# A change to a kernel

A Trainium2 kernel in raw Bass. Each change is traced through the code before it is run; then its result is given, and at the end why.

## The inputs

The reference program's inputs, by name, type and shape:

~~~text
L0_attn_x: float32 [8, 1024, 256]
L0_attn_w_qkv: float32 [768, 256]
L0_attn_w_proj: float32 [256, 256]
L0_attn_b_proj: float32 [256]
L0_ffn_gate_w: float32 [16, 256]
L0_ffn_gate_b: float32 [16]
L0_ffn_We1: float32 [16, 256, 128]
L0_ffn_be1: float32 [16, 128]
L0_ffn_We2: float32 [16, 128, 256]
L0_ffn_be2: float32 [16, 256]
L0_ffn_We3: float32 [16, 256, 128]
L0_ffn_be3: float32 [16, 128]
L0_ffn_ws1: float32 [256, 256]
L0_ffn_bs1: float32 [256]
L0_ffn_ws2: float32 [256, 256]
L0_ffn_bs2: float32 [256]
L0_ffn_ws3: float32 [256, 256]
L0_ffn_bs3: float32 [256]
~~~

## The kernel

This version passes the check below. Parts that the changes do not touch are left out, as marked.

~~~python
from contextlib import ExitStack
import numpy as np
import concourse.bass as bass
from concourse import mybir
FP32, BF16 = mybir.dt.float32, mybir.dt.bfloat16
I32, U32 = mybir.dt.int32, mybir.dt.uint32
ALU, ACT, AX = mybir.AluOpType, mybir.ActivationFunctionType, mybir.AxisListType
P = 128
BATCHES, SEQ, C = 8, 1024, 256
TOKENS = BATCHES * SEQ
NT = SEQ // P
KC = C // P
E, GROUPS, INTER = 16, 4, 128
PER_GROUP = E // GROUPS
SHARED = 2 * INTER
HALF = SEQ // 2
HEADS, HD = 16, 16
# ... lines 18 to 24 stand in the diff
SPARE_TILES = TILES - 2 * TOKENS // P
XG_ROWS = SPARE + SPARE_TILES * P
TQ = P * 2
BE13, BE2 = 0, E * 2 * INTER
BS2 = BE2 + E * C
BPROJ = BS2 + C
NBIAS = BPROJ + C
LOOPED = (6, 142)
class Names:
    pass
class At:
    def __init__(self, k, q=0, n=4):
        self.k, self.q, self.n = k, q, n
    def __add__(self, d):
        return At(self.k + d, self.q, self.n)
    def times(self, m, d=0):
        if isinstance(self.q, int):
            return m * (self.n * self.q + self.k) + d
        return self.q * (m * self.n) + (m * self.k + d)
    def slot(self, n):
        return self.k % n
    def turn(self, n, m, d=0):
        if isinstance(self.q, int):
            return m * ((self.n * self.q + self.k) // n) + d
        return self.q * (m * (self.n // n)) + (m * (self.k // n) + d)
def wait(eng, sem, count):
    if not isinstance(count, int) or count > 0:
        eng.wait_ge(sem, count)
def apart(eng, passed):
    eng.sem_inc(passed, 1)
class Chain:
    def __init__(self, eng, sem, base=0, passed=None):
        self.eng, self.sem, self.base, self.n, self.passed = eng, sem, base, 0, passed
    def did(self, ins):
        self.n += 1
        ins.then_inc(self.sem, 1)
    def settle(self):
        self.eng.wait_ge(self.sem, self.base + self.n)
        if self.passed is not None:
            apart(self.eng, self.passed)
    def then(self, ins):
        self.did(ins)
        self.settle()
def allocate(nc, ctx):
    m = Names()
    def sb(name, shape, dt=FP32):
        return ctx.enter_context(nc.sbuf_tensor(name, shape, dt))
    m.xres = sb("xres", [P, BATCHES, NT, C])
    m.w13 = sb("w13", [P, E * KC * 2 * INTER])
    m.w2 = sb("w2", [P, E * C])
    m.bias_rows = sb("bias_rows", [P, NBIAS], BF16)
# ... lines 76 to 85 left out
    m.ones3 = sb("ones3", [P, P], BF16)
    m.ones_b = sb("ones_b", [P, P], BF16)
    m.before = sb("before", [P, P], BF16)
    m.rev = sb("rev", [P, E])
    m.earlier = sb("earlier", [P, GROUPS, GROUPS])
    m.region0 = sb("region0", [P, E])
    m.part = sb("part", [P, 1])
    m.tile_no = sb("tile_no", [P, 2])
# ... lines 94 to 96 left out
    m.pad = sb("pad", [P, ROW])
# ... lines 98 to 101 left out
    m.mv = sb("mv", [P, NT, 2])
    m.ve = sb("ve", [P, NT])
    m.rstd = sb("rstd", [P, NT])
    m.mr = sb("mr", [P, NT])
    m.nmr = sb("nmr", [P, NT])
    m.mx = sb("mx", [P, NT])
# ... lines 108 to 116 stand in the diff
    m.pr = sb("pr", [P, NT, E])
    m.sc = sb("sc", [P, NT, E])
    m.ms = sb("ms", [P, NT, E])
    m.e1 = sb("e1", [P, NT, E])
    m.ms2 = sb("ms2", [P, NT, E])
    m.pos = sb("pos", [P, NT, E])
    m.chosen = sb("chosen", [P, 2, NT, E])
# ... lines 124 to 135 left out
    m.weight = sb("weight", [P, 2, NT])
# ... lines 137 to 139 left out
    m.carry = sb("carry", [P, E])
# ... lines 141 to 146 left out
    m.past = sb("past", [P, 2, E])
    m.past_d = sb("past_d", [P, 2, E])
# ... lines 149 to 158 stand in the diff
    m.k_sb = sb("k_sb", [P, 2, C])
    m.v_sb = sb("v_sb", [P, 2, KC, P + 1])
# ... lines 161 to 165 left out
    m.bank = [ctx.enter_context(nc.psum_tensor(f"bank{i}", [P, 512], FP32)) for i in range(8)]
    m.xs = [m.rows[:, h * NT * ROW:(h + 1) * NT * ROW].rearrange("p (i r) -> p i r", i=NT) for h in range(2)]
    m.yl = m.rows[:, 0:2 * NT * C].rearrange("p (k n) -> p k n", k=2)
    m.yl2 = m.w13[:, 0:2 * NT * C].rearrange("p (k n) -> p k n", k=2)
    def part(at, n, width):
        return m.rows[:, at:at + n * width].rearrange("p (n w) -> p n w", n=n)
    m.rin = part(0, 4, ROW)
# ... lines 173 to 177 left out
    m.table = m.xnT[0:1, 0, 0:2 * TQ].bitcast(I32)
    m.gT = m.work[:, 0:2 * HALF].rearrange("p (m n) -> p m n", m=2)
    m.silu = m.work[:, 2 * HALF:4 * HALF].rearrange("p (m n) -> p m n", m=2)
    m.qT = m.work[:, :].rearrange("p (m n) -> p m n", m=2)
    return m
def setup_stage(nc, m, d, sem):
    m.passed = sem("waits_passed")
    made, loaded, split, bounced, zeroed = (sem(n) for n in (
# ... lines 186 to 192 left out
    with nc.Block() as block:
        @block.sync
        def _(sp):
            sp.dma_start(bias_f, d.biases.rearrange("(p f) -> p f", p=P)).then_inc(loaded, 16)
# ... lines 197 to 205 left out
            sp.dma_start(m.bias_rows[0:3, :], d.bias_parts).then_inc(placed, 16)
            sp.wait_ge(placed, 16)
        @block.vector
        def _(dve):
            ch = Chain(dve, chain_s)
            nc.vector.memset(m.bias_rows[:, :].bitcast(U32), 0).then_inc(zeroed, 1)
            dve.wait_ge(loaded, 16)
# ... lines 213 to 224 left out
        def _(pool):
# ... lines 226 to 246 left out
            ch.did(nc.gpsimd.affine_select(out=m.earlier[:], in_=m.earlier[:], compare_op=ALU.is_ge, fill=1.0,
                                           base=0, pattern=[[-1, GROUPS], [1, GROUPS]], channel_multiplier=0))
            hm = m.head_mask[:].rearrange("p (h d) -> p h d", d=HD)
            ch.did(nc.gpsimd.affine_select(out=hm, in_=hm, compare_op=ALU.is_ge, fill=0.0, base=0,
                                           pattern=[[-HD, CH], [0, HD]], channel_multiplier=1))
# ... lines 252 to 258 stand in the diff
            ch.did(nc.gpsimd.affine_select(out=m.head_of[:], in_=m.head_of[:], compare_op=ALU.is_ge, fill=0.0,
# ... lines 260 to 266 stand in the diff
    s.rstd_ready = sem(f"rstd_ready{layer}")
    s.xn_ready = sem(f"xn_ready{layer}")
# ... lines 269 to 271 left out
    s.shift_ready = sem(f"shift_ready{layer}")
# ... lines 273 to 285 left out
    s.pads_ready = sem(f"pads_ready{layer}")
    s.rows_ready = sem(f"rows_ready{layer}")
# ... lines 288 to 293 stand in the diff
        x_in, weights_in = sem("x_in"), sem("ffn_weights_in")
        later_in, spare_out = sem("later_weights_in"), sem("spare_out")
        loads = [(m.gate_w[:], d.gate_w), (m.gate_b[:], d.gate_b), (m.ws1[:], d.ws1), (m.ws3[:], d.ws3),
                 (m.ws2[:], d.ws2), (m.bs1[:], d.bs1), (m.bs3[:], d.bs3)]
    xT_ps, logits_ps, rank_ps = m.bank[0:2], m.bank[2], m.bank[3]
    h1_ps, h3_ps = m.bank[4:6], m.bank[6:8]
    y_ps = [h1_ps[0], h3_ps[0]]
    logits = logits_ps[:, 0:NT * E].rearrange("p (i e) -> p i e", e=E)
    ranks = rank_ps[:, 0:(NT + 1) * E].rearrange("p (i e) -> p i e", e=E)
    def batches(eng, body):
        body(At(0, n=2))
        body(At(1, n=2))
        with eng.Fori(1, BATCHES // 2 - 1) as q:
            body(At(0, q, n=2))
            body(At(1, q, n=2))
        body(At(BATCHES - 2, n=2))
        body(At(BATCHES - 1, n=2))
# ... lines 311 to 320 stand in the diff
                sp.dma_start(dst, src).then_inc(weights_in, 16)
            sp.wait_ge(x_in, 16)
            with sp.Fori(1, BATCHES) as b:
                sp.dma_start(m.xres[:, bass.ds(b, 1), :, :].rearrange("p b j c -> p (b j c)"),
                             xv[bass.ds(b, 1)].rearrange("b p n -> (b p) n")).then_inc(x_in, 16)
                sp.wait_ge(x_in, b * 16 + 16)
                apart(sp, m.passed)
            for dst, src in ((m.w13[:], d.w13), (m.w2[:], d.w2), (m.w_qkv[:], d.w_qkv), (m.w_proj[:], d.w_proj)):
                sp.dma_start(dst, src).then_inc(later_in, 16)
            for i in range(SPARE_TILES):
                sp.dma_start(d.xg[SPARE + i * P:SPARE + (i + 1) * P, :], m.pad[:]).then_inc(spare_out, 16)
# ... lines 332 to 337 stand in the diff
                wait(pe, s.xn_ready, b.times(1, 1))
                for n in range(4):
                    g, c = divmod(n, KC)
                    wait(pe, s.xT_copied, b.times(4, n - 1))
                    for j in range(4):
                        last = nc.tensor.transpose(xT_ps[n % 2][:, j * P:(j + 1) * P],
                                                   m.xs[b.slot(2)][:, 4 * g + j, c * P:(c + 1) * P], m.ident[:])
                    last.then_inc(s.xT_ready, 1)
# ... lines 346 to 352 left out
            def up(b, u):
# ... lines 354 to 384 left out
            transpose(At(0, n=2))
            def body(b):
                gate(b)
# ... lines 388 to 395 stand in the diff
                down(b, 1)
            batches(pe, body)
            pe.wait_ge(s.table_ready, 1)
            for n in range(4):
                last = nc.tensor.matmul(xT_ps[0][:, n * P:(n + 1) * P], m.tabf[:, n:n + 1].to_broadcast([P, P]),
# ... lines 401 to 403 left out
        def _(act):
            def normalise(b):
                wait(act, s.rstd_ready, b.times(1, 1))
                for i in range(NT):
                    last = nc.scalar.activation(
                        m.xs[b.slot(2)][:, i, 0:C], m.xres[:, bass.ds(b.times(1), 1), i, :].rearrange("p b c -> p (b c)"),
                        ACT.Identity, bias=m.nmr[:, i:i + 1], scale=m.rstd[:, i:i + 1])
                last.then_inc(s.xn_ready, 1)
            def copy_xT(b):
                for n in range(4):
                    g, c = divmod(n, KC)
                    wait(act, s.xT_ready, b.times(4, n + 1))
                    nc.scalar.copy(m.xnT[:, c, g * HALF:(g + 1) * HALF], xT_ps[n % 2][:]).then_inc(s.xT_copied, 1)
            def silu(b, u):
                mi = u % 2
                wait(act, s.h1_ready, b.times(4, u + 1))
                nc.scalar.activation(m.silu[:, mi, :], h1_ps[mi][:], ACT.Silu,
                                     bias=m.bs1[:, mi:mi + 1]).then_inc(s.silu_ready, 1)
            def body(b):
                wait(act, s.shift_ready, b.times(1, 1))
# ... lines 424 to 432 stand in the diff
            if layer == 0:
                act.wait_ge(weights_in, 16 * len(loads))
            normalise(At(0, n=2))
            copy_xT(At(0, n=2))
            batches(act, body)
        @block.vector
        def _(dve):
            def stats(b):
                if layer == 0:
                    wait(dve, x_in, b.times(16, 16))
                apart(dve, m.passed)
                for i in range(NT):
                    last = nc.vector.bn_stats(
                        m.stat[:, i, :], m.xres[:, bass.ds(b.times(1), 1), i, :].rearrange("p b c -> p (b c)"))
                return last
            def aggregate():
                for i in range(NT):
                    last = nc.vector.bn_aggr(m.mv[:, i, :], m.stat[:, i, :])
                last.then_inc(s.stats_ready, 1)
            def gated(b, u):
                mi = u % 2
                wait(dve, s.h3_ready, b.times(4, u + 1))
                wait(dve, s.silu_ready, b.times(4, u + 1))
                nc.vector.scalar_tensor_tensor(m.gT[:, mi, :], h3_ps[mi][:], m.bs3[:, mi:mi + 1], m.silu[:, mi, :],
                                               ALU.add, ALU.mult).then_inc(s.gated_ready, 1)
            def add_shared(b, k):
                wait(dve, s.y_ready, b.times(4, k + 1))
# ... lines 460 to 478 stand in the diff
                ch.then(TT(m.lo[:], pairs[:, :, :, 0], pairs[:, :, :, 1], ALU.min))
                ch.did(TT(m.t1[:], m.hi[:, :, 0:1], m.hi[:, :, 1:2], ALU.max))
                ch.did(TT(m.mn[:], m.hi[:, :, 0:1], m.hi[:, :, 1:2], ALU.min))
                ch.then(TT(m.ml[:], m.lo[:, :, 0:1], m.lo[:, :, 1:2], ALU.max))
                ch.then(TT(m.t2[:], m.mn[:], m.ml[:], ALU.max))
                ch.then(TT(m.gs[:], m.t1[:], m.t2[:], ALU.add))
            def group_mask(b, ch):
# ... lines 486 to 490 left out
                ch.then(TT(m.eq[:], m.eq[:], earlier, ALU.mult))
                ch.then(TT(m.gt[:], m.gt[:], m.eq[:], ALU.add))
                ch.then(TR(m.rk[:], m.gt[:], AX.X, ALU.add))
                ch.then(nc.vector.tensor_scalar(m.cap[:], m.rk[:].rearrange("p i g -> p (i g)"), 1.5, -2e38,
                                                ALU.subtract, ALU.mult))
                ch.then(TT(m.ms[:].rearrange("p i (g u) -> p (i g) u", u=PER_GROUP),
# ... lines 497 to 513 stand in the diff
                for k in range(2):
                    last = TT(m.prod[:, k], m.chosen[:, k], m.pr[:], ALU.mult)
                ch.then(last)
                TR(m.weight[:].rearrange("p k i -> p (k i)"), flat, AX.X, ALU.add).then_inc(s.weights_ready, 1)
            def slots(b, ch):
# ... lines 519 to 521 left out
                TT(m.carry[:], m.carry[:], ranks[:, NT, :], ALU.add).then_inc(s.rank_read, 1)
# ... lines 523 to 525 left out
                ch.then(TR(m.slot_f[:].rearrange("p k i -> p (k i)"), m.prod[:].rearrange("p k i e -> p (k i) e"),
                           AX.X, ALU.add))
                nc.vector.tensor_copy(m.slots[:, b.slot(2)], m.slot_f[:]).then_inc(s.slots_ready, 1)
                wait(dve, s.rank_read, b.times(1, 1))
            def body(b):
                ch = Chain(dve, s.route_steps, b.times(ROUTE_STEPS, 1))
# ... lines 532 to 552 stand in the diff
                add_shared(b, 2)
                add_shared(b, 3)
                assert ch.n == ROUTE_STEPS, ch.n
            ch = Chain(dve, s.route_steps)
            if layer == 0:
                dve.wait_ge(weights_in, 16 * len(loads))
            nc.vector.tensor_copy(m.carry[:], m.region0[:])
            ch.then(stats(At(0, n=2)))
            aggregate()
# ... lines 562 to 568 stand in the diff
            ch.then(nc.vector.tensor_copy(m.nt[:], m.cs[:]))
            ch.did(nc.vector.tensor_scalar(m.delta[:], m.nt[:], float(-P), float(REGION), ALU.mult, ALU.add))
            a, b_, step = m.nt, m.inc_a, 1
            while step < E:
                ch.did(nc.vector.tensor_copy(b_[:, 0:step], a[:, 0:step]))
                ch.then(TT(b_[:, step:], a[:, step:], a[:, 0:E - step], ALU.add))
                a, b_, step = b_, (m.inc_b if b_ is m.inc_a else m.inc_a), 2 * step
            inc = a[:].rearrange("p (o e) -> p o e", o=1).to_broadcast([P, 2, E])
            no = m.tile_no[:].rearrange("p (j o) -> p j o", o=1).to_broadcast([P, 2, E])
            ch.then(TT(m.past[:], no, inc, ALU.is_ge))
# ... lines 579 to 591 stand in the diff
                wait(pool, s.stats_ready, b.times(1, 1))
                wait(pool, scattered[b.slot(2)], b.turn(2, 16 * 2 * NT))
                apart(pool, m.passed)
                ch.then(nc.gpsimd.tensor_scalar(m.ve[:], m.mv[:, :, 1], LN_EPS, None, ALU.add))
                ch.then(nc.gpsimd.tensor_tensor(m.rstd[:], m.ve[:], m.minus_half[:], ALU.pow))
                ch.then(nc.gpsimd.tensor_tensor(m.mr[:], m.mv[:, :, 0], m.rstd[:], ALU.mult))
# ... lines 598 to 615 stand in the diff
                    for i in range(NT):
                        nc.gpsimd.indirect_dma_start(
                            out=d.xg, out_offset=bass.IndirectOffsetOnAxis(ap=m.slots[:, b.slot(2), k, i:i + 1], axis=0),
                            in_=xs[:, i, :], in_offset=None).then_inc(scattered[b.slot(2)], 16)
            small = dict(allow_small_or_imprecise_dtypes=True)
# ... lines 621 to 634 stand in the diff
    s.rT_copied = sem(f"rT_copied{layer}")
    s.rh_ready = sem(f"rh_ready{layer}")
# ... lines 637 to 641 left out
    s.ry_scaled = sem(f"ry_scaled{layer}")
    s.rmeta_ready = sem(f"rmeta_ready{layer}")
    s.rmeta_steps = sem(f"rmeta_steps{layer}")
# ... lines 645 to 655 stand in the diff
            step(At(t))
    def real(t):
        return not isinstance(t.q, int) or 0 <= t.k < TILES
    with nc.Block() as block:
        @block.sync
        def _(sp):
            def load(t):
                wait(sp, s.rT_ready, t.times(1, -3))
                wait(sp, s.rmeta_ready, t.times(1, -3))
                apart(sp, m.passed)
                row = sp.value_load(m.table[0:1, bass.ds(t.times(1, TQ), 1)], min_val=0, max_val=XG_ROWS - P)
                sp.dma_start(m.rin[:, t.slot(4), :], d.xg[bass.ds(row, P), :]).then_inc(rows_in[t.slot(4)], 16)
# ... lines 668 to 673 stand in the diff
                    wait(pe, rows_in[a.slot(4)], a.turn(4, 16, 16))
                    wait(pe, s.rT_copied, a.times(1, -1))
                    for c in range(KC):
                        last = nc.tensor.transpose(rT_ps[a.slot(2)][:, c * P:(c + 1) * P],
# ... lines 678 to 692 stand in the diff
                    wait(pe, s.rgated_ready, g.times(1, 1))
                    wait(pe, s.rgT_copied, g.times(1, -1))
                    nc.tensor.transpose(gT_ps[g.slot(2)][:, 0:P], m.rg[:, g.slot(2), :],
# ... lines 696 to 710 stand in the diff
                a = t + 1
                if real(a):
                    wait(act, s.rT_ready, a.times(1, 1))
                    wait(act, s.rh_ready, a.times(1, -1))
                    nc.scalar.copy(m.rT[:, a.slot(2), :], rT_ps[a.slot(2)][:, 0:C]).then_inc(s.rT_copied, 1)
# ... lines 716 to 721 left out
                if real(g):
                    wait(act, s.rgT_ready, g.times(1, 1))
                    wait(act, s.ry_ready, g.times(1, -1))
                    nc.scalar.copy(m.rgT[:, g.slot(2), :], gT_ps[g.slot(2)][:, 0:P]).then_inc(s.rgT_copied, 1)
            steps(act, step)
# ... lines 727 to 738 stand in the diff
                    wait(dve, rows_out[y.slot(4)], y.turn(4, 16))
# ... lines 740 to 763 stand in the diff
                apart(pool, m.passed)
                nc.gpsimd.indirect_dma_start(
# ... lines 766 to 777 stand in the diff
    s = Names()
    s.routed_in = sem("routed_in")
    s.combined = sem("combined")
    s.a_stats_ready = sem("a_stats_ready")
    s.a_rstd_ready = sem("a_rstd_ready")
    s.a_xn_ready = sem("a_xn_ready")
# ... lines 784 to 798 left out
    s.a_rstd_steps = sem("a_rstd_steps")
    s.v_ones = sem("v_ones")
    xT_ps, kv_ps, ctx_ps, q_ps = (m.bank[2 * n:2 * n + 2] for n in range(4))
# ... lines 802 to 805 left out
        body(At(0, n=1))
# ... lines 807 to 809 left out
    def is_last(b):
        return isinstance(b.q, int) and b.k == BATCHES - 1
    with nc.Block() as block:
        @block.sync
        def _(sp):
            yv = d.yt.rearrange("(k b p j) c -> b p k (j c)", k=2, b=BATCHES, p=P)
            def load(b):
                wait(sp, s.combined, b.times(1))
                sp.dma_start(m.yl, yv[bass.ds(b.times(1), 1)].rearrange("b p k n -> (b p) k n")
                             ).then_inc(s.routed_in, 16)
            batches(sp, load)
        @block.tensor
        def _(pe):
            def transpose(b):
                wait(pe, s.a_xn_ready, b.times(1, 1))
                for n in range(4):
                    g, c = divmod(n, KC)
                    wait(pe, s.a_xT_copied, b.times(4, n - 1))
                    for j in range(4):
                        last = nc.tensor.transpose(xT_ps[n % 2][:, j * P:(j + 1) * P],
                                                   xn[:, 4 * g + j, c * P:(c + 1) * P], m.ident[:])
                    last.then_inc(s.a_xT_ready, 1)
# ... lines 832 to 894 left out
                        project(b, i - 2)
            transpose(At(0, n=1))
# ... lines 897 to 915 stand in the diff
                    nc.scalar.activation(m.k_sb[:, i % 2, :], kv_ps[i % 2][:, 0:C], ACT.Relu)
# ... lines 917 to 936 stand in the diff
        def _(dve):
            STEPS = 2 + 2 * NT
            TT = nc.vector.tensor_tensor
            def combine(b, ch):
                x = m.xres[:, bass.ds(b.times(1), 1), :, :].rearrange("p b i c -> p (b i c)")
                wait(dve, s.routed_in, b.times(16, 16))
                ch.then(TT(x, x, m.yl[:, 0, :], ALU.add))
                TT(x, x, m.yl[:, 1, :], ALU.add).then_inc(s.combined, 1)
                wait(dve, s.combined, b.times(1, 1))
                apart(dve, m.passed)
                for i in range(NT):
                    last = nc.vector.bn_stats(
# ... lines 949 to 954 stand in the diff
                last.then_inc(s.a_stats_ready, 1)
            def mixer(b):
                wait(dve, s.ctx_ready, b.times(NT, NT))
                for c in range(KC):
                    TT(m.mix[:, c, 0:P], ctx_ps[c][:, 0:P], m.head_mask[:], ALU.mult)
                    last = nc.vector.tensor_scalar(m.mix[:, c, P:W], m.head_of[:], ctx_ps[c][:, P:P + 1], None,
                                                   ALU.mult)
                last.then_inc(s.mixer_ready, 1)
            def scale(b, i, ch):
# ... lines 964 to 968 left out
                TT(m.o_sb[:, i % 2, :].rearrange("p (c h d) -> p c h d", c=KC, h=CH),
                   o[:, :, 0:P].rearrange("p c (h d) -> p c h d", h=CH),
                   m.z[:, i % 2].rearrange("p c (h o) -> p c h o", o=1).to_broadcast([P, KC, CH, HD]),
                   ALU.mult).then_inc(s.out_scaled, 1)
            def add(b, i):
                wait(dve, s.proj_ready, b.times(NT, i + 1))
                x = m.xres[:, bass.ds(b.times(1), 1), i, :].rearrange("p b c -> p (b c)")
                TT(x, x, proj_ps[i % 2][:, 0:C], ALU.add).then_inc(s.proj_added, 1)
# ... lines 977 to 986 stand in the diff
                    if i >= 2:
                        add(b, i - 2)
            batches(dve, body)
        @block.gpsimd
        def _(pool):
# ... lines 992 to 997 stand in the diff
                ch.then(nc.gpsimd.tensor_tensor(m.mr[:], m.mv[:, :, 0], m.rstd[:], ALU.mult))
                nc.gpsimd.tensor_scalar(m.nmr[:], m.mr[:], -1.0, None, ALU.mult).then_inc(s.a_rstd_ready, 1)
            batches(pool, rstd)
def final_stage(nc, m, d, sem):
# ... lines 1002 to 1005 left out
        body(At(0, n=2))
        body(At(1, n=2))
# ... lines 1008 to 1010 left out
    with nc.Block() as block:
        @block.sync
        def _(sp):
            yv = d.yt.rearrange("(k b p j) c -> b p k (j c)", k=2, b=BATCHES, p=P)
            def load(b):
                wait(sp, added, b.times(1, -1))
                sp.dma_start(buf[b.slot(2)], yv[bass.ds(b.times(1), 1)].rearrange("b p k n -> (b p) k n")
                             ).then_inc(routed_in[b.slot(2)], 16)
            batches(sp, load)
        @block.vector
        def _(dve):
            def body(b):
                x = m.xres[:, bass.ds(b.times(1), 1), :, :].rearrange("p b i c -> p (b i c)")
                y = buf[b.slot(2)]
                wait(dve, routed_in[b.slot(2)], b.turn(2, 16, 16))
                Chain(dve, steps_s, b.times(1)).then(nc.vector.tensor_tensor(x, x, y[:, 0, :], ALU.add))
                nc.vector.tensor_tensor(x, x, y[:, 1, :], ALU.add).then_inc(added, 1)
            batches(dve, body)
        @block.scalar
        def _(act):
            ov = d.out.rearrange("b (p j) c -> b p (j c)", p=P)
            def store(b):
                wait(act, added, b.times(1, 1))
                act.dma_start(ov[bass.ds(b.times(1), 1)].rearrange("b p n -> (b p) n"),
                              m.xres[:, bass.ds(b.times(1), 1), :, :].rearrange("p b i c -> p (b i c)")
                              ).then_inc(stored, 16)
            batches(act, store)
            act.wait_ge(stored, 16 * BATCHES)
def build(nc, drams):
# ... lines 1040 to 1043 left out
    d.w13 = drams["w13"]
    d.w2 = drams["w2"]
# ... lines 1046 to 1054 left out
    d.xg = nc.dram_tensor("expert_rows", (XG_ROWS, ROW), FP32, kind="Internal").ap()
# ... lines 1056 to 1059 left out
        def sem(name):
            return ctx.enter_context(nc.semaphore(name))
# ... lines 1062 to 1068 left out
def kernel(**inputs):
# ... lines 1070 to 1073 left out
    def chunks(w):
        return w.reshape(-1, P, w.shape[1]).transpose(1, 0, 2)
    w13 = np.concatenate([a[f + "We1"], a[f + "We3"]], axis=2)
    be13 = np.concatenate([a[f + "be1"], a[f + "be3"]], axis=1)
    laid = {
# ... lines 1079 to 1085 stand in the diff
        "ws2": chunks(a[f + "ws2"]),
        "bs1": a[f + "bs1"].reshape(KC, P).T,
        "bs3": a[f + "bs3"].reshape(KC, P).T,
# ... lines 1089 to 1103 left out
~~~

## The check

Each version is built for the chip and then run in the instruction-level simulator with its race detector on. The run must end, and the outputs must be finite and agree with the reference within bounds. A version can fail by a data race, a semaphore race, a deadlock, NaN or inf, wrong values, a read of memory that it has not written, or a refusal by the build. The simulator fills memory that was never written with NaN and refuses most reads of bytes that still belong to an earlier tile.

## Change 1, to the kernel above

~~~diff
--- before.py
+++ after.py
@@ -18,7 +18,7 @@
 CH = P // HD
 LN_EPS = 1e-5
 EPS = float(np.finfo(np.float32).eps)
-ROW = C + 4
+ROW = C + 5
 REGION = TOKENS + P
 TILES = 2 * TOKENS // P + E
 SPARE = E * REGION
@@ -108,9 +108,8 @@
     m.sm = sb("sm", [P, NT])
     m.rs = sb("rs", [P, NT])
     m.m1 = sb("m1", [P, NT])
-    m.r1 = sb("r1", [P, NT])
+    m.rr = sb("rr", [P, 2, NT])
     m.m2 = sb("m2", [P, NT])
-    m.r2 = sb("r2", [P, NT])
     m.tok = sb("tok", [P, NT])
     m.sh = sb("sh", [P, NT, E])
     m.ex = sb("ex", [P, NT, E])
@@ -149,10 +148,10 @@
     m.tabf = sb("tabf", [P, 4])
     m.tabr = sb("tabr", [P, 2])
     m.first = sb("first", [P, 2])
-    m.pad_to = sb("pad_to", [P, E], U32)
+    m.pad_to = sb("pad_to", [P, E], I32)
     m.expert_of = sb("expert_of", [P, TILES])
     m.rf = sb("rf", [P, 4, 2])
-    m.rw2 = sb("rw2", [P, 4, 2])
+    m.rw0 = sb("rw0", [P, 4])
     m.rw = sb("rw", [P, 4])
     m.rdest = sb("rdest", [P, 4], U32)
     m.xn = sb("xn", [P, NT, C])
@@ -252,7 +251,7 @@
             ch.did(nc.gpsimd.affine_select(out=m.head_of[:], in_=m.head_of[:], compare_op=ALU.is_ge, fill=0.0,
                                            base=0, pattern=[[-HD, CH]], channel_multiplier=1))
             ch.did(nc.gpsimd.memset(m.pad[:, C:C + 1], float(2 * TOKENS)))
-            ch.did(nc.gpsimd.memset(m.pad[:, C + 1:C + 2], -1.0))
+            ch.did(nc.gpsimd.memset(m.pad[:, C + 1:C + 3], -1.0))
             ch.settle()
             ch.did(nc.gpsimd.affine_select(out=hm, in_=hm, compare_op=ALU.is_ge, fill=0.0, base=HD - 1,
                                            pattern=[[HD, CH], [0, HD]], channel_multiplier=-1))
@@ -260,7 +259,7 @@
                                            base=HD - 1, pattern=[[HD, CH]], channel_multiplier=-1))
             ch.settle()
 ROUTE_STEPS = 35
-META_STEPS = 7
+META_STEPS = 6
 def ffn_route_stage(nc, m, d, sem, layer):
     s = Names()
     s.stats_ready = sem(f"stats_ready{layer}")
@@ -288,6 +287,7 @@
     s.table_ready = sem(f"table_ready{layer}")
     s.route_steps = sem(f"route_steps{layer}")
     s.meta_steps = sem(f"meta_steps{layer}")
+    s.meta_written = sem(f"meta_written{layer}")
     scattered = [sem(f"scattered{layer}_{h}") for h in range(2)]
     padded = sem(f"padded{layer}")
     if layer == 0:
@@ -311,10 +311,7 @@
     def is_last(b):
         return isinstance(b.q, int) and b.k == BATCHES - 1
     with nc.Block() as block:
-        @block.sync
-        def _(sp):
-            if layer:
-                return
+        def load_all(sp):
             xv = d.x.rearrange("b (p j) c -> b p (j c)", p=P)
             sp.dma_start(m.xres[:, 0, :, :].rearrange("p j c -> p (j c)"), xv[0]).then_inc(x_in, 16)
             for dst, src in loads:
@@ -332,6 +329,17 @@
             sp.wait_ge(weights_in, 16 * len(loads))
             sp.wait_ge(later_in, 64)
             sp.wait_ge(spare_out, 16 * SPARE_TILES)
+        @block.sync
+        def _(sp):
+            if layer == 0:
+                load_all(sp)
+            sp.wait_ge(s.pads_ready, 1)
+            _, starts = nc.values_load_multi_w_load_instructions(
+                m.pad_to[0:1, :], engines=(sp.engine,), min_val=0, max_val=SPARE - P,
+                skip_runtime_bounds_check_because="a region holds a row for every token and a tile more")
+            for start in starts:
+                sp.dma_start(d.xg[bass.ds(start, P), :], m.pad[:]).then_inc(padded, 16)
+            sp.wait_ge(padded, 16 * E)
         @block.tensor
         def _(pe):
             def transpose(b):
@@ -388,8 +396,8 @@
                 up(b, 0)
                 up(b, 1)
                 down(b, 0)
+                up(b, 2)
                 rank(b)
-                up(b, 2)
                 up(b, 3)
                 if not is_last(b):
                     transpose(b + 1)
@@ -424,9 +432,9 @@
                 nc.scalar.activation(m.ex[:], m.sh[:], ACT.Exp).then_inc(s.exp_ready, 1)
                 silu(b, 0)
                 silu(b, 1)
+                silu(b, 2)
                 if not is_last(b):
                     normalise(b + 1)
-                silu(b, 2)
                 silu(b, 3)
                 if not is_last(b):
                     copy_xT(b + 1)
@@ -460,19 +468,19 @@
                 x = m.xres[:, bass.ds(b.times(1), 1), 2 * k:2 * k + 2, :].rearrange("p b t c -> p (b t c)")
                 nc.vector.scalar_tensor_tensor(x, y_ps[k % 2][:], 0.5, x, ALU.mult, ALU.add).then_inc(s.y_added, 1)
             def per_tile(ap):
-                return ap[:].rearrange("p (i o) -> p i o", o=1).to_broadcast([P, NT, E])
+                return ap.rearrange("p (i o) -> p i o", o=1).to_broadcast([P, NT, E])
             def per_expert(ap):
                 return ap[:].rearrange("p (o e) -> p o e", o=1).to_broadcast([P, NT, E])
             TT, TR = nc.vector.tensor_tensor, nc.vector.tensor_reduce
             def scores(b, ch):
                 wait(dve, s.logits_ready, b.times(1, 1))
                 ch.then(TR(m.mx[:], logits, AX.X, ALU.max))
-                TT(m.sh[:], logits, per_tile(m.mx), ALU.subtract).then_inc(s.shift_ready, 1)
+                TT(m.sh[:], logits, per_tile(m.mx[:]), ALU.subtract).then_inc(s.shift_ready, 1)
             def groups(b, ch):
                 wait(dve, s.exp_ready, b.times(1, 1))
                 ch.then(TR(m.sm[:], m.ex[:], AX.X, ALU.add))
                 ch.then(nc.vector.reciprocal(m.rs[:], m.sm[:]))
-                ch.then(TT(m.pr[:], m.ex[:], per_tile(m.rs), ALU.mult))
+                ch.then(TT(m.pr[:], m.ex[:], per_tile(m.rs[:]), ALU.mult))
                 ch.then(TT(m.sc[:], m.pr[:], per_expert(m.gate_b), ALU.add))
                 pairs = m.sc[:].rearrange("p i (g u v) -> p (i g) u v", u=2, v=2)
                 ch.did(TT(m.hi[:], pairs[:, :, :, 0], pairs[:, :, :, 1], ALU.max))
@@ -497,17 +505,17 @@
                            m.sc[:].rearrange("p i (g u) -> p (i g) u", u=PER_GROUP),
                            m.cap[:].rearrange("p (n o) -> p n o", o=1).to_broadcast([P, NT * GROUPS, PER_GROUP]),
                            ALU.min))
-            def choose(ch, scores_ap, best, k, r):
+            def choose(ch, scores_ap, best, k):
                 ch.then(TR(best[:], scores_ap, AX.X, ALU.max))
-                ch.then(TT(m.e1[:], scores_ap, per_tile(best), ALU.is_equal))
+                ch.then(TT(m.e1[:], scores_ap, per_tile(best[:]), ALU.is_equal))
                 ch.then(TT(m.e1[:], m.e1[:], per_expert(m.rev), ALU.mult))
-                ch.then(TR(r[:], m.e1[:], AX.X, ALU.max))
-                ch.then(TT(m.chosen[:, k], per_expert(m.rev), per_tile(r), ALU.is_equal))
+                ch.then(TR(m.rr[:, k], m.e1[:], AX.X, ALU.max))
+                ch.then(TT(m.chosen[:, k], per_expert(m.rev), per_tile(m.rr[:, k]), ALU.is_equal))
             def second(b, ch):
                 ch.then(nc.vector.scalar_tensor_tensor(
                     m.ms2[:].rearrange("p i e -> p (i e)"), m.chosen[:, 0].rearrange("p i e -> p (i e)"), -3e38,
                     m.ms[:].rearrange("p i e -> p (i e)"), ALU.mult, ALU.add))
-                choose(ch, m.ms2[:], m.m2, 1, m.r2)
+                choose(ch, m.ms2[:], m.m2, 1)
                 TT(m.sel[:, 0:NT, :], m.chosen[:, 0], m.chosen[:, 1], ALU.add).then_inc(s.sel_ready, 1)
             def weights(b, ch):
                 flat = m.prod[:].rearrange("p k i e -> p (k i) e")
@@ -532,21 +540,21 @@
                 scores(b, ch)
                 groups(b, ch)
                 gated(b, 0)
+                if is_last(b):
+                    ch.then(nc.vector.tensor_copy(m.first[:], m.tile_no[:]))
+                else:
+                    ch.then(stats(b + 1))
+                    wait(dve, s.rstd_ready, b.times(1, 1))
+                    apart(dve, m.passed)
+                    aggregate()
+                gated(b, 1)
                 group_mask(b, ch)
-                choose(ch, m.ms[:], m.m1, 0, m.r1)
-                gated(b, 1)
+                add_shared(b, 0)
+                wait(dve, s.meta_written, b.times(1))
+                choose(ch, m.ms[:], m.m1, 0)
+                add_shared(b, 1)
                 second(b, ch)
                 weights(b, ch)
-                add_shared(b, 0)
-                add_shared(b, 1)
-                if not is_last(b):
-                    last = stats(b + 1)
-                else:
-                    last = nc.vector.tensor_copy(m.first[:], m.tile_no[:])
-                ch.then(last)
-                if not is_last(b):
-                    apart(dve, m.passed)
-                    aggregate()
                 gated(b, 2)
                 slots(b, ch)
                 gated(b, 3)
@@ -562,7 +570,7 @@
             batches(dve, body)
             ch = Chain(dve, s.route_steps, BATCHES * ROUTE_STEPS + 1)
             dve.wait_ge(s.rank_read, BATCHES)
-            ch.did(nc.vector.tensor_scalar(m.pad_to[:], m.carry[:], m.part[:], None, ALU.add))
+            nc.vector.tensor_copy(m.pad_to[:], m.carry[:]).then_inc(s.pads_ready, 1)
             ch.then(TT(m.nt[:], m.carry[:], m.region0[:], ALU.subtract))
             ch.then(nc.vector.tensor_scalar(m.ci[:], m.nt[:], float(P - 1), None, ALU.add))
             ch.then(nc.vector.tensor_scalar(m.cs[:], m.ci[:], 7, None, ALU.arith_shift_right))
@@ -579,13 +587,13 @@
             ch.did(TR(m.tabr[:], m.past[:], AX.X, ALU.add))
             ch.then(TT(m.past_d[:], m.past[:], m.delta[:].rearrange("p (o e) -> p o e", o=1).to_broadcast([P, 2, E]),
                        ALU.mult))
-            ch.did(nc.vector.tensor_scalar(m.tabf[:, 0:2], m.tabr[:], float(E - 1), None, ALU.min))
+            ch.did(nc.vector.tensor_scalar(m.tabf[:, 0:2], m.tabr[:], float(E - 1), float(C), ALU.min, ALU.mult))
             ch.then(TR(m.first[:], m.past_d[:], AX.X, ALU.add))
             nc.vector.scalar_tensor_tensor(m.tabf[:, 2:4], m.tile_no[:], float(P), m.first[:], ALU.mult,
                                            ALU.add).then_inc(s.table_ready, 1)
             dve.wait_ge(s.rows_ready, 1)
             nc.vector.tensor_copy(m.table, xT_ps[0][0:1, :])
-            nc.vector.tensor_copy(m.expert_of[:], xT_ps[0][:, 0:TILES])
+            nc.vector.tensor_scalar(m.expert_of[:], xT_ps[0][:, 0:TILES], 1.0 / C, None, ALU.mult)
         @block.gpsimd
         def _(pool):
             def rstd(b, ch):
@@ -598,18 +606,18 @@
                 nc.gpsimd.tensor_scalar(m.nmr[:], m.mr[:], -1.0, None, ALU.mult).then_inc(s.rstd_ready, 1)
             def body(b):
                 ch = Chain(pool, s.meta_steps, b.times(META_STEPS, 3), m.passed)
+                if not is_last(b):
+                    rstd(b + 1, ch)
                 xs = m.xs[b.slot(2)]
                 wait(pool, s.xn_ready, b.times(1, 1))
                 wait(pool, s.weights_ready, b.times(1, 1))
                 apart(pool, m.passed)
                 ch.did(nc.gpsimd.tensor_copy(xs[:, :, C:C + 1], m.tok[:].rearrange("p (i o) -> p i o", o=1)))
-                ch.did(nc.gpsimd.tensor_scalar(xs[:, :, C + 1:C + 2], m.r1[:].rearrange("p (i o) -> p i o", o=1),
+                ch.did(nc.gpsimd.tensor_scalar(xs[:, :, C + 1:C + 3], m.rr[:].rearrange("p k i -> p i k"),
                                                -1.0, float(E), ALU.mult, ALU.add))
-                ch.then(nc.gpsimd.tensor_scalar(xs[:, :, C + 2:C + 4], m.weight[:].rearrange("p k i -> p i k"),
+                ch.then(nc.gpsimd.tensor_scalar(xs[:, :, C + 3:C + 5], m.weight[:].rearrange("p k i -> p i k"),
                                                 0.5, None, ALU.mult))
-                ch.then(nc.gpsimd.tensor_scalar(m.tok[:], m.tok[:], float(SEQ), None, ALU.add))
-                if not is_last(b):
-                    rstd(b + 1, ch)
+                nc.gpsimd.tensor_scalar(m.tok[:], m.tok[:], float(SEQ), None, ALU.add).then_inc(s.meta_written, 1)
                 wait(pool, s.slots_ready, b.times(1, 1))
                 apart(pool, m.passed)
                 for k in range(2):
@@ -621,14 +629,8 @@
             nc.gpsimd.iota(m.tok[:], [[1, NT]], base=0, channel_multiplier=NT, **small)
             rstd(At(0, n=2), Chain(pool, s.meta_steps, 0, m.passed))
             batches(pool, body)
-            pool.wait_ge(s.route_steps, BATCHES * ROUTE_STEPS + 2)
-            for e in range(E):
-                nc.gpsimd.indirect_dma_start(
-                    out=d.xg, out_offset=bass.IndirectOffsetOnAxis(ap=m.pad_to[:, e:e + 1], axis=0),
-                    in_=m.pad[:], in_offset=None).then_inc(padded, 16)
             for h in range(2):
                 pool.wait_ge(scattered[h], 16 * NT * BATCHES)
-            pool.wait_ge(padded, 16 * E)
 def routed_stage(nc, m, d, sem, layer):
     s = Names()
     s.rT_ready = sem(f"rT_ready{layer}")
@@ -645,11 +647,13 @@
     rows_in = [sem(f"rows_in{layer}_{n}") for n in range(4)]
     rows_out = [sem(f"rows_out{layer}_{n}") for n in range(4)]
     rT_ps, h_ps, gT_ps, y_ps = (m.bank[2 * n:2 * n + 2] for n in range(4))
-    def steps(eng, step):
+    def steps(eng, step, begin=None):
         lo, hi = LOOPED
         for t in range(-1, lo):
             step(At(t))
         with eng.Fori(0, (hi - lo) // 4) as q:
+            if begin:
+                begin(q)
             for r in range(4):
                 step(At(lo + r, q))
         for t in range(hi, TILES + 2):
@@ -668,6 +672,16 @@
             steps(sp, lambda t: load(t) if real(t) else None)
         @block.tensor
         def _(pe):
+            values = []
+            def begin(q):
+                _, loaded = nc.values_load_multi_w_load_instructions(
+                    m.table[0:1, bass.ds(q * 4 + (LOOPED[0] - 2), 6)], engines=(pe.engine,),
+                    min_val=0, max_val=(E - 1) * C, skip_runtime_bounds_check_because="the table's making bounds them")
+                values[:] = loaded
+            def weights_at(t):
+                if not isinstance(t.q, int):
+                    return values[t.k - (LOOPED[0] - 2)]
+                return pe.value_load(m.table[0:1, t.k:t.k + 1], min_val=0, max_val=(E - 1) * C)
             def step(t):
                 a = t + 1
                 if real(a):
@@ -678,15 +692,15 @@
                                                    m.rin[:, a.slot(4), c * P:(c + 1) * P], m.ident[:])
                     last.then_inc(s.rT_ready, 1)
                 if real(t):
-                    e = pe.value_load(m.table[0:1, bass.ds(t.times(1), 1)], min_val=0, max_val=E - 1)
+                    e = weights_at(t)
                     wait(pe, s.rT_copied, t.times(1, 1))
                     wait(pe, s.rgated_ready, t.times(1, -1))
                     h = h_ps[t.slot(2)][:, 0:2 * INTER]
                     for c in range(KC):
                         nc.tensor.matmul(h, m.rT[:, t.slot(2), c * P:(c + 1) * P],
-                                         m.w13[:, bass.ds(e * (KC * 2 * INTER) + c * 2 * INTER, 2 * INTER)],
+                                         m.w13[:, c * E * C:(c + 1) * E * C][:, bass.ds(e, C)],
                                          start=c == 0, stop=False)
-                    nc.tensor.matmul(h, m.ones3[:], m.bias_rows[:, bass.ds(e * (2 * INTER) + BE13, 2 * INTER)],
+                    nc.tensor.matmul(h, m.ones3[:], m.bias_rows[:, BE13:BE13 + E * C][:, bass.ds(e, C)],
                                      start=False, stop=True).then_inc(s.rh_ready, 1)
                 g = t + -1
                 if real(g):
@@ -696,15 +710,15 @@
                                         m.ident[:]).then_inc(s.rgT_ready, 1)
                 y = t + -2
                 if real(y):
-                    e = pe.value_load(m.table[0:1, bass.ds(y.times(1), 1)], min_val=0, max_val=E - 1)
+                    e = weights_at(y)
                     wait(pe, s.rgT_copied, y.times(1, 1))
                     wait(pe, s.ry_scaled, y.times(1, -1))
                     nc.tensor.matmul(y_ps[y.slot(2)][:, 0:C], m.rgT[:, y.slot(2), :],
-                                     m.w2[:, bass.ds(e * C, C)], start=True, stop=False)
+                                     m.w2[:, bass.ds(e, C)], start=True, stop=False)
                     nc.tensor.matmul(y_ps[y.slot(2)][:, 0:C], m.ones3[:],
-                                     m.bias_rows[:, bass.ds(e * C + BE2, C)],
+                                     m.bias_rows[:, BE2:BE2 + E * C][:, bass.ds(e, C)],
                                      start=False, stop=True).then_inc(s.ry_ready, 1)
-            steps(pe, step)
+            steps(pe, step, begin)
         @block.scalar
         def _(act):
             def step(t):
@@ -727,12 +741,26 @@
         @block.vector
         def _(dve):
             def step(t):
+                a, y = t + 1, t + -2
+                n = a.slot(4)
+                r, flag = m.rin[:, n, :], m.rf[:, n, :]
+                ch = Chain(dve, s.rmeta_steps, a.times(2))
+                if real(a):
+                    wait(dve, rows_in[n], a.turn(4, 16, 16))
+                    wait(dve, rows_out[n], a.turn(4, 16))
+                    ch.did(nc.vector.tensor_tensor(flag, r[:, C + 1:C + 3],
+                                                   m.expert_of[:, bass.ds(a.times(1), 1)].to_broadcast([P, 2]),
+                                                   ALU.is_equal))
                 if real(t):
                     wait(dve, s.rsilu_ready, t.times(1, 1))
                     wait(dve, s.rgT_ready, t.times(1, -1))
                     nc.vector.tensor_tensor(m.rg[:, t.slot(2), :], h_ps[t.slot(2)][:, INTER:2 * INTER],
                                             m.rsilu[:, t.slot(2), :], ALU.mult).then_inc(s.rgated_ready, 1)
-                y = t + -2
+                if real(a):
+                    ch.settle()
+                    nc.vector.tensor_scalar(m.rdest[:, n:n + 1], flag[:, 1:2], float(TOKENS), r[:, C:C + 1],
+                                            ALU.mult, ALU.add)
+                    ch.did(nc.vector.tensor_scalar(m.rw0[:, n:n + 1], flag[:, 0:1], r[:, C + 3:C + 4], None, ALU.mult))
                 if real(y):
                     wait(dve, s.ry_ready, y.times(1, 1))
                     wait(dve, s.rmeta_ready, y.times(1, 1))
@@ -740,24 +768,13 @@
                     nc.vector.tensor_scalar(m.ry[:, y.slot(4), :], y_ps[y.slot(2)][:, 0:C],
                                             m.rw[:, y.slot(4):y.slot(4) + 1], None,
                                             ALU.mult).then_inc(s.ry_scaled, 1)
+                if real(a):
+                    ch.settle()
+                    nc.vector.scalar_tensor_tensor(m.rw[:, n:n + 1], flag[:, 1:2], r[:, C + 4:C + 5],
+                                                   m.rw0[:, n:n + 1], ALU.mult, ALU.add).then_inc(s.rmeta_ready, 1)
             steps(dve, step)
         @block.gpsimd
         def _(pool):
-            def meta(t):
-                n = t.slot(4)
-                r = m.rin[:, n, :]
-                ch = Chain(pool, s.rmeta_steps, t.times(5), m.passed)
-                wait(pool, rows_in[n], t.turn(4, 16, 16))
-                wait(pool, s.ry_scaled, t.times(1, -3))
-                wait(pool, rows_out[n], t.turn(4, 16))
-                ch.then(nc.gpsimd.tensor_tensor(m.rf[:, n, 1:2], r[:, C + 1:C + 2],
-                                                m.expert_of[:, bass.ds(t.times(1), 1)], ALU.subtract))
-                ch.then(nc.gpsimd.tensor_scalar(m.rf[:, n, 0:1], m.rf[:, n, 1:2], 0.0, None, ALU.is_equal))
-                ch.then(nc.gpsimd.tensor_scalar(m.rf[:, n, 1:2], m.rf[:, n, 0:1], -1.0, 1.0, ALU.mult, ALU.add))
-                ch.then(nc.gpsimd.tensor_tensor(m.rw2[:, n, :], m.rf[:, n, :], r[:, C + 2:C + 4], ALU.mult))
-                ch.did(nc.gpsimd.tensor_tensor(m.rw[:, n:n + 1], m.rw2[:, n, 0:1], m.rw2[:, n, 1:2], ALU.add))
-                nc.gpsimd.tensor_scalar(m.rdest[:, n:n + 1], m.rf[:, n, 1:2], float(TOKENS), r[:, C:C + 1],
-                                        ALU.mult, ALU.add).then_inc(s.rmeta_ready, 1)
             def scatter(y):
                 wait(pool, s.ry_scaled, y.times(1, 1))
                 wait(pool, s.rmeta_ready, y.times(1, 1))
@@ -766,12 +783,7 @@
                     out=d.yt, out_offset=bass.IndirectOffsetOnAxis(ap=m.rdest[:, y.slot(4):y.slot(4) + 1], axis=0),
                     in_=m.ry[:, y.slot(4), :], in_offset=None,
                     bounds_check=2 * TOKENS - 1, oob_is_err=False).then_inc(rows_out[y.slot(4)], 16)
-            def step(t):
-                if real(t):
-                    meta(t)
-                if real(t + -2):
-                    scatter(t + -2)
-            steps(pool, step)
+            steps(pool, lambda t: scatter(t + -2) if real(t + -2) else None)
             for n in range(4):
                 pool.wait_ge(rows_out[n], 16 * (TILES // 4))
 def attention_stage(nc, m, d, sem):
@@ -897,19 +909,22 @@
             batches(pe, body)
         @block.scalar
         def _(act):
-            def normalise(b):
+            def normalise(b, tiles):
                 wait(act, s.a_rstd_ready, b.times(1, 1))
-                for i in range(NT):
+                for i in tiles:
                     last = nc.scalar.activation(
                         xn[:, i, :], m.xres[:, bass.ds(b.times(1), 1), i, :].rearrange("p b c -> p (b c)"),
                         ACT.Identity, bias=m.nmr[:, i:i + 1], scale=m.rstd[:, i:i + 1])
-                last.then_inc(s.a_xn_ready, 1)
+                if i == NT - 1:
+                    last.then_inc(s.a_xn_ready, 1)
             def copy_xT(b):
                 for n in range(4):
                     g, c = divmod(n, KC)
                     wait(act, s.a_xT_ready, b.times(4, n + 1))
                     nc.scalar.copy(m.xnT[:, c, g * HALF:(g + 1) * HALF], xT_ps[n % 2][:]).then_inc(s.a_xT_copied, 1)
             def body(b):
+                if not is_last(b):
+                    at = dict(zip(range(NT // 2 + 1, NT), (range(0, 3), range(3, 6), range(6, NT))))
                 for i in range(NT):
                     wait(act, s.kv_ready, b.times(NT, i + 1))
                     wait(act, s.ctx_ready, b.times(NT, i - 1))
@@ -917,20 +932,21 @@
                     nc.scalar.copy(m.v_sb[:, i % 2, :, 0:P],
                                    kv_ps[i % 2][:, C:2 * C].rearrange("p (c n) -> p c n", c=KC)
                                    ).then_inc(s.kv_copied, 1)
+                    if not is_last(b) and i in at:
+                        normalise(b + 1, at[i])
                 for n in range(4):
                     g, mi = divmod(n, 2)
                     wait(act, s.q_ready, b.times(4, n + 1))
                     nc.scalar.activation(m.qT[:, mi, g * HALF:(g + 1) * HALF], q_ps[n % 2][:],
                                          ACT.Relu).then_inc(s.q_copied, 1)
                 if not is_last(b):
-                    normalise(b + 1)
                     copy_xT(b + 1)
                 for i in range(NT):
                     wait(act, s.oT_ready, b.times(NT, i + 1))
                     wait(act, s.proj_ready, b.times(NT, i - 1))
                     nc.scalar.copy(m.oT[:, i % 2, :], oT_ps[i % 2][:, 0:C]).then_inc(s.oT_copied, 1)
             act.wait_ge(s.v_ones, 1)
-            normalise(At(0, n=1))
+            normalise(At(0, n=1), range(NT))
             copy_xT(At(0, n=1))
             batches(act, body)
         @block.vector
@@ -949,6 +965,7 @@
                         m.stat[:, i, :], m.xres[:, bass.ds(b.times(1), 1), i, :].rearrange("p b c -> p (b c)"))
                 ch.did(last)
                 ch.settle()
+                wait(dve, s.a_rstd_ready, b.times(1))
                 apart(dve, m.passed)
                 for i in range(NT):
                     last = nc.vector.bn_aggr(m.mv[:, i, :], m.stat[:, i, :])
@@ -977,10 +994,10 @@
             nc.vector.memset(m.v_sb[:], 1.0).then_inc(s.v_ones, 1)
             combine(At(0, n=1), Chain(dve, s.a_steps))
             def body(b):
-                mixer(b)
                 ch = Chain(dve, s.a_steps, b.times(STEPS, 2))
                 if not is_last(b):
                     combine(b + 1, ch)
+                mixer(b)
                 for i in range(NT + 2):
                     if i < NT:
                         scale(b, i, ch)
@@ -992,6 +1009,7 @@
             def rstd(b):
                 ch = Chain(pool, s.a_rstd_steps, b.times(3), m.passed)
                 wait(pool, s.a_stats_ready, b.times(1, 1))
+                wait(pool, s.a_xn_ready, b.times(1))
                 apart(pool, m.passed)
                 ch.then(nc.gpsimd.tensor_scalar(m.ve[:], m.mv[:, :, 1], LN_EPS, None, ALU.add))
                 ch.then(nc.gpsimd.tensor_tensor(m.rstd[:], m.ve[:], m.minus_half[:], ALU.pow))
@@ -1079,7 +1097,7 @@
         "x": a["L0_attn_x"],
         "gate_w": chunks(a[f + "gate_w"].T),
         "gate_b": np.broadcast_to(a[f + "gate_b"], (P, E)),
-        "w13": w13.reshape(E, KC, P, 2 * INTER).transpose(2, 0, 1, 3).reshape(P, -1),
+        "w13": w13.reshape(E, KC, P, 2 * INTER).transpose(2, 1, 0, 3).reshape(P, -1),
         "w2": a[f + "We2"].transpose(1, 0, 2).reshape(P, -1),
         "ws1": chunks(a[f + "ws1"]),
         "ws3": chunks(a[f + "ws3"]),
~~~

### Trace

1. Hunks in order.
- `ROW` 260 to 261; `r1`, `r2` become `rr [P,2,NT]`; `pad_to` becomes I32; `rw2` becomes `rw0`.
- Pad columns C+1 and C+2 are set to -1; `META_STEPS` 7 to 6; new semaphore `meta_written`.
- SP now writes the 16 pads by plain DMA from register starts.
- PE issues `up(b,2)` before `rank(b)`; ACT issues `silu(b,2)` before `normalise(b+1)`.
- DVE: stats and aggregate, gates, shared adds and choices are reordered; `pad_to` is a copy of `carry`.
- Table entries are premultiplied by C; `expert_of` is scaled by 1/C.
- Pool: `rstd(b+1)` moves ahead of the row metadata; the pad scatters go.
- Routed: PE preloads six values per trip; the metadata moves from Pool to DVE.
- Attention: `normalise` is split, `combine` moves before `mixer`, two waits are added.
- Host: `w13` is laid out by chunk, then expert.

2. Row format. The writers fill C, C+1:C+3 and C+3:C+5, which is 1+2+2 = 5 columns, so `ROW = C + 5` is covered before each scatter. Source `m.rr` as `p k i -> p i k` is [P,8,2], matching the output. `choose` writes both `rr[:, k]` before `weights_ready`, on which Pool waits. The general fill of `pad` columns C+3 and C+4 is in left-out lines.

3. Pool step counts. `rstd` adds 3, and `did, did, then` adds 3, so 6 per body. The initial `rstd` gives base 3; body 0 runs 3 to 9, body 3 starts at 21, body 7 at 45 and reaches 48. `b.times(META_STEPS, 3)` agrees. The `tok` update increments `meta_written` instead.

4. Is the next read of `tok` ordered behind its update, given the Trainium skill's GPSIMD warning that successive Pool instructions are no barrier between cores? Each `tok` access keeps the same partitions. Moreover DVE in body b waits `meta_written >= b` before `choose`, and Pool reads `tok` after `weights_ready >= b+1`. The same wait protects `rr` and `weight` from being overwritten while metadata b-1 is read. Body 0 waits for nothing, rightly; body 7 waits for 7.

5. Does the earlier `rstd(b+1)` overwrite `nmr` or `rstd` under `normalise(b)`? It waits `stats_ready >= b+2`. DVE gives that after `scores(b)`, which waited on `logits_ready`, which comes after transposes that waited on `xn_ready` of b. So normalise b is over. `aggregate` overwrites `mv` after `wait(dve, s.rstd_ready, b.times(1, 1))`, hence after `rstd(b)` read it. The xs slot wait for b=1 is `At(2).turn(2,256)` = 256, the scatters of batch 0, already issued. Closed.

6. Can the FFN reorder cycle? PE: up0, up1, down0, up2, rank, up3. DVE: gated0, stats, gated1, group_mask, add0, meta wait, choose, add1, second, weights, gated2, slots, gated3. Banks 4 and 6 for up2 are freed by add0 and add1, which need only down0. Rank needs `sel_ready` from `second`, which does not need up2 or rank. ACT does silu2, then normalise(b+1), whose rstd depends on stats after gated0. Pool runs rstd(b+1) without waiting on the current row. Meta b-1 needs slots of nothing newer than b-1. No cycle appears. The body of `up`, with its bank wait, is left out; in the old order the shared adds also came after `sel_ready`, which released rank, so rank alone could not have guarded those banks.

7. DVE step count: each body still has one stats step or one copy to `first`, and the choices are unchanged in number, so 35 holds. After the loop the removed `did` only lowers later counts, and the Pool wait on `route_steps` went with it.

8. Pads. `carry` ends at region start plus count. The maximum is 15·REGION + TOKENS = 16·REGION − P = SPARE − P, the declared bound. SP reads `pad_to[0:1]` after `pads_ready`, incremented by the copy. DVE had waited `rank_read >= 8`. Each DMA writes P rows from the first free row, disjoint from scattered rows and from the next region; the 16 completions total 256, waited in full. `padded` has no other user. Layer 1 repeats this with its own semaphores; `load_all` is skipped there, and every wait in it at layer 0 concerns SP's own DMAs. Sixteen live registers on SP: the Trainium skill does not say the limit.

9. Table. `min(tabr,15)*256` is at most 3840, exact in fp32; times 1/256 recovers the expert exactly. `w13` slice c is E·C = 4096 wide, with `ds(e,256)` ending at 4096 at most; host order (2,1,0,3) gives partition, chunk, expert, column. Both bias blocks and `w2` use stride 256 as well. All match.

10. Preloaded values. In the loop `t.k` is 6..9 and `y.k` is 4..7. Indices `k-4` are 2..5 and 0..3, six values. Loads start at 4q+4: q=0 loads 4..9; q=17 loads 72..77, and tile 74 at r=0 has index 2; q=33 loads 136..141, and the last t is 141, index 5. Steps 142 onward have integer q and load singly. Closed.

11. DVE metadata. At t=-1, a=0, base 0: the flag raises to 1, settle 1; rw0 raises to 2, settle 2; then `rw` and `rmeta_ready`. At a=1 the base is 2; at a=143 it is 286. `real(a)` excludes 144. `rdest` has no increment of its own, but it precedes `rw0`, whose count is waited, on an engine the Trainium skill calls strict FIFO. For same-engine reads the skill warns that DRAIN does not make a read-after-write safe: `flag` and `rw0` are each read only after a settle, and `rw` after `rmeta_ready`.

12. Reuse there. Slot n of `rdest` for a is rewritten after `rows_out[n] >= 16*(a//4)`: for a=4, 16, the scatter of tile 0. That scatter needs `ry_scaled` of 0, issued at t=2, whereas a=4 is at t=3, so no deadlock. `load(4)` waits for `rmeta_ready >= 1`, so `rin` is read first. Pool's scatter waits on `rmeta_ready` and `ry_scaled`.

13. Metadata values. Flags compare C+1:C+3, the first and second expert, with the tile's expert. Exactly one matches on a real row, giving destination token or token+TOKENS and the fitting weight. On a pad both flags are 0 and the destination is 2·TOKENS, beyond `bounds_check` 2·TOKENS−1, so it is dropped. Both operands of each two-input instruction start at partition 0, which clears the quadrant hazard.

14. Attention. `at` maps 5, 6, 7 to tiles 0-2, 3-5, 6-7; only the last part increments `a_xn_ready`. kv_ready for i=5 follows all transposes of b, so overwriting `xn` is ordered. `combine(b+1)` needs the load released by combine b, plus rstd b, neither behind `mixer(b)`; ACT's stall at i=5 therefore ends. Pool now waits `a_xn_ready >= b+1` for rstd(b+1), which protects `nmr`; aggregate waits `a_rstd_ready >= b+1`, which protects `mv`. `a_steps` order is unchanged because `mixer` has no chain step.

15. Weighing. No printed access fails. The riskiest new access is DVE rewriting `rr` and `weight` while Pool may still read them, closed by `wait(dve, s.meta_written, b.times(1))`. Residual doubt lies in register demand of the sixteen starts and in left-out uses of the changed names. The forecast is a pass.

Verdict before the run: it passes the check (chance of passing: 85 in 100).

### Result

The version passed the check.

## Why change 1 passed

A near version failed with a data race:

~~~text
RaceCondition: Single-core race (core 0)
WRITE(mv) without proper synchronization with prior op READ(mv) which is Pool instruction #365, but this WRITE is only synchronized with Pool instructions through #364.
Prior Instruction I-5561 :  PL TensorScalarPtr out=[dt.float32@ve_set:[[8, 128], [1, 8]]] in=[dt.float32@mv_set+1:[[16, 128], [2, 8]], 0.00001] op0=AluOpType.add reverse0=False op1=AluOpType.bypass reverse1=False apply_transpose=False is_tensor_scalar_addr=False is_scalar_tensor_tensor=False is_tensor_tensor_scan=False negate_second_output=False  update:S[a_rstd_steps]++1
[cut]
~~~

From that version to this one:

~~~diff
--- before.py
+++ after.py
@@ -545,4 +545,5 @@
                 else:
                     ch.then(stats(b + 1))
+                    wait(dve, s.rstd_ready, b.times(1, 1))
                     apart(dve, m.passed)
                     aggregate()
@@ -965,4 +966,5 @@
                 ch.did(last)
                 ch.settle()
+                wait(dve, s.a_rstd_ready, b.times(1))
                 apart(dve, m.passed)
                 for i in range(NT):
@@ -1008,4 +1010,5 @@
                 ch = Chain(pool, s.a_rstd_steps, b.times(3), m.passed)
                 wait(pool, s.a_stats_ready, b.times(1, 1))
+                wait(pool, s.a_xn_ready, b.times(1))
                 apart(pool, m.passed)
                 ch.then(nc.gpsimd.tensor_scalar(m.ve[:], m.mv[:, :, 1], LN_EPS, None, ALU.add))
~~~

The change moves `combine(b + 1, ch)` ahead of `mixer(b)` in attention. In the old order `mixer(b)` came first, and its `ctx_ready` wait likely carried the ordering: context for batch b needs `xn` of b, which ACT makes only after `a_rstd_ready`. Part of that chain is in left-out lines.

With the new order, the `bn_aggr` writes to `m.mv` for b+1 could come while Pool still reads `m.mv` for b. `ch.settle()` covers only DVE's own steps. The line that keeps it right is `wait(dve, s.a_rstd_ready, b.times(1))`: called with b+1 it asks for b+1 increments, so Pool's `rstd` of batch b has finished. That semaphore rises on the `nmr` instruction, after `ch.then` has settled both readers of `mv`.

The near version lacked this line. Its message names WRITE(mv) against a Pool READ(mv), the add into `ve` that updates `a_rstd_steps`, Pool instruction #365, with synchronisation only through #364. That is the attention `rstd`; the writer is likely the `bn_aggr` in `combine`.

The deciding rule comes from the message and from the code: DVE may overwrite a shared buffer only after a wait covering Pool's last read. The Trainium skill likewise says that engines synchronise only through semaphores. Not run on a chip.

The trace in hindsight. The forecast was right. Step 14 decided it: "aggregate waits `a_rstd_ready >= b+1`, which protects `mv`". Step 6 is false in "which need only down0": on DVE's queue `add_shared(b, 0)` also follows `group_mask`, and `add_shared(b, 1)` also follows the `meta_written` wait and `choose`. Its finding of no cycle stands. Steps 2, 6 and 14 rested partly on left-out lines: the fill of `pad`, the body of `up`, and the transposes and `kv_ready` of attention. The result settles for the simulator step 8's doubt about sixteen start registers, and those left-out uses.

To carry over. When a producer for the next batch moves ahead of a stage whose wait indirectly proved that another engine had read a single-buffered tile, check that a wait covering that reader's completion, directly or through other engines, still precedes the overwrite.
